# A change to a kernel

A Trainium2 kernel in raw Bass. Each change is traced through the code before it is run; then its result is given, and at the end why.

## The inputs

From the reference program:

~~~python
kernel_name = 'mk_early_fusion_embed_d1_tok_img768_r4_8785c7'
~~~

The reference program's inputs, by name, type and shape:

~~~text
x: float32 [64, 3, 224, 224]
x_txt: int32 [64, 77]
L0_tok_W: float32 [192, 768]
L0_tok_b: float32 [192]
L0_tok_class_token: float32 [192]
L0_tok_pos_emb: float32 [197, 192]
L0_txt_emb: float32 [8000, 192]
L0_txt_Wq: float32 [64, 192]
L0_txt_bq: float32 [192]
L0_txt_Wk: float32 [64, 192]
L0_txt_bk: float32 [192]
L0_txt_Wv: float32 [64, 192]
L0_txt_bv: float32 [192]
L0_txt_Wf: float32 [192, 192]
L0_txt_bf: float32 [192]
L0_txt_g1: float32 [192]
L0_txt_b1: float32 [192]
L0_txt_g2: float32 [192]
L0_txt_b2: float32 [192]
L0_attn_Wq: float32 [192, 256]
L0_attn_Wk: float32 [192, 256]
L0_attn_Wv: float32 [192, 256]
L0_attn_Wo: float32 [256, 192]
L0_attn_Wg: float32 [192, 192]
L0_ffn_ln_w: float32 [192]
L0_ffn_w_router: float32 [192, 16]
L0_ffn_wi: float32 [16, 192, 768]
L0_ffn_wo: float32 [16, 768, 192]
~~~

## The kernel

This version passes the check below. Parts that the changes do not touch are left out, as marked.

~~~python
from contextlib import ExitStack
import numpy as np
import concourse.bass as bass
from concourse import mybir
F32 = mybir.dt.float32
I32 = mybir.dt.int32
BF16 = mybir.dt.bfloat16
ALU = mybir.AluOpType
ACT = mybir.ActivationFunctionType
AX = mybir.AxisListType
ds = bass.ds
BATCH = 64
TXT = 77
IMG = 196
SEQ = 1 + IMG + TXT
D = 192
D0, D1 = 128, 64
VOCAB = 8000
PATCH = 768
KP = PATCH // 128
TH = 12
HD = D // TH
SLICE = D // 3
LAYERS = 2
HHALF = TH * TXT // 2
GATHERS = 4
FCOL = 4 * TXT
FSTEPS = BATCH // 4
BN_EPS = 1e-5
LN_EPS = 1e-5
C_OFF = (0, 99, 197)
C_LEN = (99, 98, 77)
CH = 99
NC_ = 3
PADT = C_OFF[2] + CH
KD = D // 96
AH, AD = 4, 64
DIM = AH * AD
AT0, AT1, AT2 = 0, SEQ, SEQ + (SEQ - C_OFF[1])
ATW = AT2 + C_LEN[2]
EXP = 16
CAP = 64
REGION = BATCH * CAP
TILE = 128
TILES = -(-BATCH * SEQ // TILE) + EXP
TABLE = EXP * REGION + TILE
NO_ROW = 1 << 20
ROW = 2 * D + 4
F = 768
FC = F // 128
class Chain:
    def __init__(self, engine, sem):
        self.engine, self.sem, self.base, self.n = engine, sem, 0, 0
    def step(self, instruction):
        instruction.then_inc(self.sem, 1)
        self.n += 1
    def settle(self):
        self.engine.wait_ge(self.sem, self.base + self.n)
    def enter(self, offset):
        self.outer, self.base, self.n = (self.base + self.n, self.base + self.n + offset, 0)
        self.start = self.outer
    def leave(self, per_turn, turns):
        assert self.n == per_turn, self.n
        self.base, self.n = self.start + per_turn * turns, 0
class Scope:
    def __init__(self, nc, ctx, prefix):
        self.nc, self.ctx, self.prefix = nc, ctx, prefix
    def sb(self, name, shape, dt=F32):
        return self.ctx.enter_context(self.nc.sbuf_tensor(f"{self.prefix}_{name}", shape, dt))
    def ps(self, name, shape, dt=F32):
        return self.ctx.enter_context(self.nc.psum_tensor(f"{self.prefix}_{name}", shape, dt))
    def sem(self, name):
        return self.ctx.enter_context(self.nc.semaphore(f"{self.prefix}_{name}"))
def text_phase(nc, io, txt, ident, sems):
    with ExitStack() as ctx:
        S = Scope(nc, ctx, "t")
        S.sem = lambda name: sems.sem(f"t_{name}")
# ... lines 78 to 83 left out
        rows = S.sb("rows", [TXT, 2, GATHERS, D])
# ... lines 85 to 87 left out
        wv = S.sb("wv", [128, D])
# ... lines 89 to 115 left out
        SC = 3 * TXT
# ... lines 117 to 134 left out
        PAIRS = BATCH // 2
        def cols(b, n=1):
            return ds(b * TXT, n * TXT)
        def turns(engine, layer, turn):
            n0, pair0 = layer * BATCH, layer * PAIRS
            for b in range(4):
                turn(b, n0 + b, pair0 + b // 2, b, 0)
            with engine.Fori(0, BATCH // 4 - 2) as j:
                for k in range(4):
                    turn(4 * j + 4 + k, 4 * j + (n0 + 4 + k), 2 * j + (pair0 + 2 + k // 2), k, j + 1)
            for b in range(BATCH - 4, BATCH + 3):
                turn(b, n0 + b, pair0 + b // 2, b % 4, b // 4)
        def has(b, ahead):
            return not isinstance(b, int) or 0 <= b + ahead < BATCH
        block = ctx.enter_context(nc.Block())
        LOADS = 9
        @block.sync
        def _(sp):
            sp.dma_start(ids[:], io["ids"]).then_inc(loaded, 16)
            sp.dma_start(pos[:], io["pos"]).then_inc(loaded, 16)
            sp.dma_start(wqk[:], io["wqk"]).then_inc(loaded, 16)
            sp.dma_start(qk_bias[:], io["qk_bias"]).then_inc(loaded, 16)
            sp.dma_start(wv[:], io["wv"]).then_inc(loaded, 16)
            sp.dma_start(wf[:], io["Wf"]).then_inc(loaded, 16)
            sp.dma_start(vecs[:], io["vecs"]).then_inc(loaded, 16)
            sp.wait_ge(cleared, 2)
            for par in range(2):
                sp.dma_start(hv[SLICE:SLICE + 1, par, :], io["ones"]).then_inc(loaded, 16)
# ... lines 163 to 179 left out
            def stage(b, par):
                pool.tensor_copy(hqk[:, par, :], h[:, 0, cols(b, 2)])
                pool.tensor_copy(hv[0:SLICE, par, :], h[0:D1, 1, cols(b, 2)]).then_inc(staged, 1)
            def turn(b, n, pair, k, quad):
                if k % 2 == 1 and has(b, 3):
                    pool.wait_ge(projected, pair + 1)
                    pool.wait_ge(v_projected, n + 1)
                    carry(pool, passed_pool)
                    stage(b + 3, k // 2)
                if has(b, -2):
                    add(b - 2, n - 2, pair, k % 2)
# ... lines 191 to 218 left out
        def _(act):
            act.wait_ge(loaded, 16 * LOADS)
            act.wait_ge(cleared, 4)
            def q_relu(pair, par):
                act.wait_ge(projected, pair + 1)
                for c in range(3):
                    a = act.activation(q_sb[:, par, c, :], ps_q[:, 2 * c * TXT:2 * (c + 1) * TXT], ACT.Relu,
                                       bias=qk_bias[:, 0, c:c + 1], scale=float(D) ** -0.5)
                a.then_inc(q_made, 1)
            def k_relu(pair, par):
                act.wait_ge(projected, pair + 1)
                for c in range(3):
                    a = act.activation(k_sb[:, par, c, :], ps_k[:, 2 * c * TXT:2 * (c + 1) * TXT], ACT.Relu,
                                       bias=qk_bias[:, 1, c:c + 1])
                a.then_inc(k_made, 1)
            def v_relu(n, slot):
                act.wait_ge(v_projected, n + 2)
                for i in range(2):
                    v4 = ps_q[0:TXT, i * D:(i + 1) * D].rearrange("p (g two d) -> p g two d", two=2, d=HD)
                    to = v_sb[0:TXT, slot + i, :].rearrange("p (g q d) -> p g q d", q=4, d=HD)[:, :, 0:4:3, :]
                    act.activation(to, v4, ACT.Relu).then_inc(v_made, 1)
            def exp(n, slot):
                act.wait_ge(turned, n + 1)
                act.activation(pt[0:TXT, slot, :, :].rearrange("p (f g) t -> p f (g t)", f=2), ps_pt[0:TXT, :, 0:2 * SC],
                               ACT.Exp).then_inc(exp_done, 1)
            def take_o(n, par):
                act.wait_ge(inverted, n + 1)
                if not isinstance(n, int) or n >= 2:
                    act.wait_ge(added, n - 1)
                act.activation(o_sb[:, par:1 + 2 * par, :], o_ps[:, par:1 + 2 * par, :], ACT.Copy).then_inc(o_out, 1)
            def turn(b, n, pair, k, quad):
                if k % 2 == 0 and has(b, 2):
                    k_relu(pair + 1, 1 - k // 2)
                if has(b, -1):
                    exp(n - 1, (k + 3) % 4)
                if k % 2 == 0 and has(b, 2):
                    q_relu(pair + 1, 1 - k // 2)
                if k % 2 == 1 and has(b, 1):
                    v_relu(n + 1, (k + 1) % 4)
                if has(b, -2):
                    take_o(n - 2, k % 2)
# ... lines 260 to 287 left out
        def _(pe):
# ... lines 289 to 291 left out
            with pe.Fori(0, BATCH // (2 * GATHERS)) as j:
                for par in range(2):
                    pe.wait_ge(gathered[par], GATHERS * (16 * j + 16))
                    for g in range(GATHERS):
                        pe.wait_ge(embedded, 2 * GATHERS * j + par * GATHERS + g + 1)
                        pe.transpose(ps_s[:, g % 2, 0:TXT], rows[:, par, g, 0:D0], ident[0:TXT, 0:TXT])
                        pe.transpose(ps_s[0:D1, g % 2, TXT:2 * TXT], rows[:, par, g, D0:D], ident[0:TXT, 0:TXT]).then_inc(rows_turned, 1)
            def project(pair, par):
                pe.wait_ge(staged, pair + 1)
                for c in range(3):
                    t = slice(2 * c * TXT, 2 * (c + 1) * TXT)
                    pe.matmul(ps_q[:, t], wqk[0:SLICE, c, :], hqk[0:SLICE, par, :], start=True, stop=True)
                    mm = pe.matmul(ps_k[:, t], wqk[SLICE:128, c, :], hqk[SLICE:128, par, :], start=True, stop=True)
                mm.then_inc(projected, 1)
            def project_v(par):
                for i in range(2):
                    pe.matmul(ps_q[0:TXT, i * D:(i + 1) * D], hv[:, par, i * TXT:(i + 1) * TXT], wv[:],
                              start=True, stop=True).then_inc(v_projected, 1)
            def keep_busy(n):
                for _ in range(n):
                    pe.matmul(ps_pt[:, 0, 0:2 * D], ident[:], wf[:].rearrange("p c d -> p (c d)"), start=True, stop=True)
            def scores(k):
                t = slice((k % 2) * TXT, (k % 2 + 1) * TXT)
                for c in range(3):
                    for r in range(4):
                        g = slice(32 * r, 32 * r + 32)
                        mm = pe.matmul(ps_s[0:TXT, r, c * TXT:(c + 1) * TXT], q_sb[g, k // 2, c, t], k_sb[g, k // 2, c, t],
                                       start=True, stop=True)
                mm.then_inc(scored, 1)
            def turn_scores(par):
                for c in range(3):
                    for r in range(4):
                        head = 4 * c + r
                        mm = pe.transpose(ps_pt[0:TXT, head // 6, (head % 6) * TXT:(head % 6 + 1) * TXT], lowered[0:TXT, par, r, c, :],
                                          ident[0:TXT, 0:TXT])
                mm.then_inc(turned, 1)
            def mix(k):
                def pairs(slot, which):
                    for out in (o_ps, d_ps):
                        for i in range(2):
                            for q, (b4, g) in enumerate(which):
                                left = v_sb[:, b4, 32 * (2 * g + i):32 * (2 * g + i) + 32] if out is o_ps else one_cols[:, i, :]
                                mm = pe.matmul(out[32 * q:32 * q + 32, slot, :], left, pt[:, b4, 2 * g + i, :], start=(i == 0), stop=(i == 1))
                    return mm
                mm = pairs(k % 2, [(k, g) for g in range(4)])
                if k % 2:
                    mm = pairs(2, [(b4, g) for b4 in (k - 1, k) for g in (4, 5)])
                mm.then_inc(mixed, 1)
# ... lines 340 to 372 left out
            for layer in range(LAYERS):
# ... lines 374 to 379 left out
                with pe.Fori(0, FSTEPS // 2) as j:
                    for par in range(2):
# ... lines 382 to 385 left out
                        pe.matmul(ps_s[0:D1, 2 + par, 0:FCOL], wf[:, 0, D0:D], lo, start=True, stop=False)
                        pe.matmul(ps_s[0:D1, 2 + par, 0:FCOL], wf[:, 1, D0:D], hi, start=False, stop=True).then_inc(f_ready, 1)
            with pe.Fori(0, FSTEPS // 2) as j:
                for par in range(2):
                    pe.wait_ge(y_ready, 2 * j + par + 1)
                    for k in range(4):
                        t = slice(k * TXT, (k + 1) * TXT)
                        pe.wait_ge(y_stored, 8 * j + 4 * par + k + 7)
                        pe.transpose(ps_s[0:TXT, k % 2, 0:D0], tb[:, par, 0, t], ident[:])
                        pe.transpose(ps_s[0:TXT, k % 2, D0:D], tb[0:D1, par, 1, t], ident[0:D1, 0:D1]).then_inc(y_turned, 1)
        @block.vector
        def _(dve):
# ... lines 398 to 431 left out
            def lower(n, par):
                s = ps_s[0:TXT, :, 0:SC].rearrange("p r (c t) -> p r c t", c=3)
                dve.wait_ge(scored, n + 1)
                dve.tensor_reduce(out=top[:, par, :, :], in_=s, axis=AX.X, op=ALU.max).then_inc(topped, 1)
                dve.wait_ge(topped, n + 1)
                dve.tensor_tensor(lowered[:, par, :, :, :], s, top[:, par, :, :].unsqueeze(3).to_broadcast(wide),
                                  ALU.subtract).then_inc(lower_done, 1)
            def invert(n, par):
                dve.wait_ge(mixed, n + 1)
                if not isinstance(n, int) or n >= 2:
                    dve.wait_ge(added, n - 1)
                dve.reciprocal(inv[:, par:1 + 2 * par, :], d_ps[:, par:1 + 2 * par, :]).then_inc(inverted, 1)
            def measure(quad, n):
                dve.wait_ge(added, n + 1)
                dve.bn_stats(out=stats[:, 0, ds(quad, 1), :], in_=h[:, 0, cols(4 * quad, 4)])
                dve.bn_stats(out=stats[0:D1, 1, ds(quad, 1), :], in_=h[0:D1, 1, cols(4 * quad, 4)]).then_inc(z_ready, 1)
            def turn(b, n, pair, k, quad):
                if has(b, 0):
                    lower(n, k % 2)
                if has(b, -2):
                    invert(n - 2, k % 2)
                if k == 2 and has(b, -6):
                    measure(quad - 1, n - 3)
            def affine(aff, count, which, n, ready):
                dve.bn_aggr(out=mv[:, 0, :], in_=stats[:, 0, 0:count, :].rearrange("p n s -> p (n s)"))
                ch.step(dve.bn_aggr(out=mv[0:D1, 1, :], in_=stats[0:D1, 1, 0:count, :].rearrange("p n s -> p (n s)")))
                ch.settle()
                dve.tensor_scalar(var_eps[:], mv[:, :, 1], BN_EPS, None, ALU.add).then_inc(var_ready, 1)
                dve.wait_ge(rstd_ready, n)
                ch.step(dve.tensor_tensor(aff[:, 0, :], vecs[:, which, :], rstd[:], ALU.mult))
                ch.settle()
                ch.step(dve.tensor_tensor(shift[:], mv[:, :, 0], aff[:, 0, :], ALU.mult))
                ch.settle()
                dve.tensor_tensor(aff[:, 1, :], vecs[:, which + 1, :], shift[:], ALU.subtract).then_inc(ready, 1)
# ... lines 466 to 491 left out
                    dve.wait_ge(y_turned, b + 1)
                    dve.tensor_copy(txt[:, ds(b, 1), :], ps_s[0:TXT, par, 0:D]).then_inc(y_stored, 1)
def carry(engine, sem):
    engine.sem_inc(sem, 1)
def fusion_phase(nc, io, out, txt, ident, rows_dram, table_dram, run, sems):
    with ExitStack() as ctx:
        S = Scope(nc, ctx, "f")
        S.sem = lambda name: sems.sem(f"f_{name}")
        xk = S.sb("patches", [128, 2, KP, 2 * CH])
        wt = S.sb("w_tok", [128, KP, D])
        posb = S.sb("pos_bias", [CH, 2, D])
        bias = S.sb("bias", [CH, 2, D])
        wq = S.sb("wq", [128, KD, DIM])
        wk = S.sb("wk", [128, KD, DIM])
        wv = S.sb("wv", [128, KD, DIM])
        wg = S.sb("wg", [128, KD, D])
        wo = S.sb("wo", [128, DIM // 128, D])
        wr = S.sb("wr", [128, KD, EXP])
        lnw = S.sb("lnw", [CH, D])
        mask = S.sb("mask", [CH, ATW])
        tri = S.sb("tri", [CH, CH], BF16)
        ones = S.sb("ones", [CH, CH], BF16)
        rank = S.sb("rank", [CH, NC_, EXP])
        minus_half = S.sb("minus_half", [CH, NC_])
        pad_ids = S.sb("pad_ids", [128, TABLE // 128], I32)
        tid = S.sb("tid", [CH, NC_])
        tid_i = S.sb("tid_i", [CH, 2, NC_], I32)
        h = S.sb("h", [CH, 4, NC_, D])
        st1, st2 = S.sb("st1", [CH, NC_, 6]), S.sb("st2", [CH, NC_, 6])
        mv1, mv2 = S.sb("mv1", [CH, NC_, 2]), S.sb("mv2", [CH, NC_, 2])
        ve1, ve2 = S.sb("ve1", [CH, NC_]), S.sb("ve2", [CH, NC_])
        rs1, rs2, rms = S.sb("rs1", [CH, NC_]), S.sb("rs2", [CH, NC_]), S.sb("rms", [CH, NC_])
        ms1, ms2, ms3 = (S.sb(n, [CH, NC_]) for n in ("ms1", "ms2", "ms3"))
        ln = S.sb("ln", [CH, NC_, D])
        xT = S.sb("xT", [128, 2, KD, PADT])
        e_sb = S.sb("e", [128, 4, SEQ])
        r_sb = S.sb("r", [128, 4, SEQ])
        qk = S.sb("qk", [128, 2, 4, PADT])
        va = S.sb("va", [128, 2, NC_, AH, AD + 1])
        th = S.sb("th", [CH, 2, NC_, D])
        at = S.sb("at", [128, AH, ATW])
        den, rden = S.sb("den", [CH, NC_, AH]), S.sb("rden", [CH, NC_, AH])
        o = S.sb("o", [CH, NC_, AH, AD])
        oT = S.sb("oT", [128, 2, PADT])
        gated = S.sb("gated", [CH, NC_, D])
        ln2 = S.sb("ln2", [CH, NC_, D])
        rt = S.sb("rt", [CH, 2, NC_, ROW])
        nT = S.sb("nT", [128, KD, PADT])
        best = S.sb("best", [CH, NC_])
        eq, less, ex = (S.sb(n, [CH, NC_, EXP]) for n in ("eq", "less", "ex"))
        esum = S.sb("esum", [CH, NC_])
        ranked = S.sb("ranked", [CH, NC_, EXP])
        first = S.sb("first", [CH, NC_])
        hot = S.sb("hot", [CH, NC_, EXP], BF16)
        at_cum, at_run = S.sb("at_cum", [CH, NC_, EXP]), S.sb("at_run", [CH, NC_, EXP])
        prio, place, over = (S.sb(n, [CH, NC_]) for n in ("prio", "place", "over"))
        slot0 = S.sb("slot0", [CH, NC_])
        slot = S.sb("slot", [CH, 2, NC_], I32)
        ob = S.sb("ob", [CH, 2, NC_, D])
        B = [S.ps(f"bank{n}", [128, 512]) for n in range(8)]
# ... lines 552 to 564 left out
        LOADS = 12
        MADE = 14
        def turns(engine, turn):
            for i in range(8):
                turn(i, i % 4, True, i >= 1, i >= 2, i >= 3, i >= 4)
            with engine.Fori(0, BATCH // 4 - 3) as j:
                for k in range(4):
                    turn(4 * j + 8 + k, k, True, True, True, True, True)
            for i in range(BATCH - 4, BATCH + 4):
                turn(i, i % 4, i < BATCH, i - 1 < BATCH, i - 2 < BATCH, i - 3 < BATCH, True)
# ... lines 575 to 578 left out
        def _(sp):
# ... lines 580 to 584 left out
            sp.dma_start(wo[:], io["a_wo"].rearrange("(k p) n -> p k n", p=128)).then_inc(loaded, 16)
            sp.dma_start(wr[:], io["w_router"]).then_inc(loaded, 16)
            sp.dma_start(lnw[:], io["ln_w"].partition_broadcast(CH)).then_inc(loaded, 16)
            sp.dma_start(mask[:], io["mask"]).then_inc(loaded, 16)
# ... lines 589 to 591 left out
            def load_patches(b, p2):
                sp.wait_ge(tok_done, b + 1)
                carry(sp, passed_sp)
                sp.dma_start(xk[:, p2, :, :].rearrange("p k t -> p (k t)"),
                             io["patches"][ds(b, 1), :, :].rearrange("b p n -> (b p) n")).then_inc(xk_in[p2], 16)
            def store_rows(b, q):
                sp.wait_ge(ob_ready, b + 1)
                carry(sp, passed_sp)
                for n in range(NC_):
                    rows = slice(0, C_LEN[n])
                    sp.dma_start(rows_v[ds(b, 1), C_OFF[n]:C_OFF[n] + C_LEN[n], :].rearrange("b t n -> (b t) n"),
                                 rt[rows, q, n, :]).then_inc(rows_out[q], 16)
                    sp.dma_start(out[ds(b, 1), C_OFF[n]:C_OFF[n] + C_LEN[n], :].rearrange("b t n -> (b t) n"),
                                 ob[rows, q, n, :]).then_inc(rows_out[q], 16)
            LAG = 5
            for b in range(LAG + 1):
# ... lines 608 to 619 left out
        def _(pool):
# ... lines 621 to 627 left out
            pool.memset(ones[:], 1.0).then_inc(made, 1)
            pool.iota(tid[:], [[CH, NC_]], base=0, channel_multiplier=1, allow_small_or_imprecise_dtypes=True).then_inc(made, 1)
            pool.wait_ge(made, MADE)
            pool.wait_ge(loaded, 16 * LOADS)
            pool.wait_ge(filled, 16)
            ch = Chain(pool, pool_chain)
            def turn(i, p4, a, b1, b2, c, d):
# ... lines 635 to 654 left out
                if d:
                    pool.wait_ge(slots_ready, i - 2)
                    carry(pool, passed_pool)
                    for n in range(NC_):
                        rows = slice(0, C_LEN[n])
                        pool.indirect_dma_start(
                            out=table_dram, out_offset=bass.IndirectOffsetOnAxis(ap=slot[rows, p2, n:n + 1], axis=0),
                            in_=tid_i[rows, p2, n:n + 1], in_offset=None,
                            bounds_check=EXP * REGION - 1, oob_is_err=False).then_inc(slots_out[p2], 16)
                if c:
                    q = 1 - p2
# ... lines 666 to 672 left out
            PER = 4
# ... lines 674 to 687 left out
        def _(act):
            act.wait_ge(made, MADE)
            def turn(i, p4, a, b1, b2, c, d):
                p2 = p4 % 2
                if a:
                    if not isinstance(i, int) or i >= 4:
                        act.wait_ge(l_ready, i - 3)
                        act.wait_ge(base_ready, i - 3)
                    act.activation(h[0:TXT, p4, 2, :], txt[:, ds(i, 1), :].rearrange("p b n -> p (b n)"), ACT.Copy).then_inc(text_ready, 1)
                if b1:
                    q = 1 - p2
                    for n in range(4):
                        act.wait_ge(qk_done, 4 * (i - 1) + n + 1)
                        act.wait_ge(fm, 4 * (i - 1) + n + 1)
                        act.activation(e_sb[:, n, :], B[3 + n][:, 0:SEQ], ACT.Exp)
                        act.activation(r_sb[:, n, :], B[3 + n][:, 0:SEQ], ACT.Relu).then_inc(qk_read, 1)
                if c:
                    act.wait_ge(nT_turned, i - 2)
                    act.activation(nT[0:96, 0, 0:SEQ], B[1][0:96, 0:SEQ], ACT.Copy)
                    act.activation(nT[0:96, 1, 0:SEQ], B[2][0:96, 0:SEQ], ACT.Copy).then_inc(nT_ready, 1)
                if b1:
                    act.wait_ge(vg_done, 4 * (i - 1) + 1)
                    act.activation(va[0:CH, q, 0:2, :, 0:AD], B[3][0:CH, :].rearrange("p (c h e) -> p c h e", c=2, h=AH), ACT.Copy).then_inc(vg_ready, 1)
                    act.wait_ge(vg_done, 4 * (i - 1) + 2)
                    act.activation(va[0:CH, q, 2, :, 0:AD], B[4][0:CH, 0:DIM].rearrange("p (h e) -> p h e", h=AH), ACT.Copy).then_inc(vg_ready, 1)
                    act.wait_ge(vg_done, 4 * (i - 1) + 3)
                    act.activation(th[:, q, 0:2, :], B[5][0:CH, 0:2 * D].rearrange("p (c n) -> p c n", c=2), ACT.Tanh, scale=0.5).then_inc(vg_ready, 1)
                    act.wait_ge(vg_done, 4 * (i - 1) + 4)
                    act.activation(th[:, q, 2, :], B[6][0:CH, 0:D], ACT.Tanh, scale=0.5).then_inc(vg_ready, 1)
                if a:
                    act.wait_ge(xT_turned, i + 1)
                    act.activation(xT[0:96, p2, 0, 0:SEQ], B[1][0:96, 0:SEQ], ACT.Copy).then_inc(xT_lo, 1)
                if b2:
                    act.wait_ge(oT_turned, i - 1)
                    act.activation(oT[:, 0, 0:SEQ], B[1][:, 0:SEQ], ACT.Copy).then_inc(oT_ready, 1)
                if c:
                    act.wait_ge(ex_in, i - 2)
                    act.activation(ex[:], less[:], ACT.Exp).then_inc(ex_ready, 1)
            turns(act, turn)
        @block.tensor
        def _(pe):
            pe.wait_ge(loaded, 16 * LOADS)
            pe.wait_ge(made, MADE)
            pe.sem_inc(tok_done, 2)
            def tokens(i, p2, part):
                if part == 0:
                    pe.wait_ge(h_ready, i + 1)
                    pe.wait_ge(xk_in[p2], 16 * ((i - p2) // 2) + 16 if isinstance(i, int) else 8 * (i - p2) + 16)
                n, runs = ((0, range(0, KP // 2)), (0, range(KP // 2, KP)), (1, range(KP)))[part]
                for k in runs:
                    mm = pe.matmul(B[0][0:CH, n * D:(n + 1) * D], xk[:, p2, k, n * CH:(n + 1) * CH], wt[:, k, :],
                                   start=(k == 0), stop=(k == KP - 1))
                if part == 2:
                    mm.then_inc(tok_done, 1)
            def turned(source):
                for k in range(KD):
                    for n in range(NC_):
                        mm = pe.transpose(B[1 + k][0:96, C_OFF[n]:C_OFF[n] + C_LEN[n]],
                                          source[0:C_LEN[n], n, 96 * k:96 * k + 96], ident[0:C_LEN[n], 0:C_LEN[n]])
                return mm
            def attend(m, p2, projected):
                pe.wait_ge(fm, 4 * m + 8)
                for g in range(2):
                    for part in range(2):
                        for r in range(2):
                            n = 4 * g + 2 * part + r
                            bank = B[3 + n % 4]
                            if n >= 4:
                                pe.wait_ge(masked, 8 * m + n - 3)
                            elif projected:
                                pe.wait_ge(qk_read, 4 * (m + 1) + n + 1)
                            kh = qk[AD * r:AD * r + AD, p2, 2 + g, :]
                            qh = qk[AD * r:AD * r + AD, p2, g, :]
                            if part == 0:
                                mm = pe.matmul(bank[0:CH, 0:SEQ], kh[:, 0:CH], qh[:, 0:SEQ], start=True, stop=True)
                            else:
                                w1 = SEQ - C_OFF[1]
                                pe.matmul(bank[0:CH, 0:w1], kh[:, C_OFF[1]:C_OFF[1] + CH], qh[:, C_OFF[1]:SEQ], start=True, stop=True)
                                mm = pe.matmul(bank[0:CH, w1:w1 + C_LEN[2]], kh[:, C_OFF[2]:PADT], qh[:, C_OFF[2]:SEQ],
                                               start=True, stop=True)
                            mm.then_inc(at_done, 1)
            def queries_keys(m, p2, attended, finished):
                pe.wait_ge(xT_lo, m + 1)
                pe.wait_ge(xT_hi, m + 1)
                if finished:
                    pe.wait_ge(h2_ready, m - 1)
                elif attended:
                    pe.wait_ge(vg_ready, 4 * m)
                for n, (w, c) in enumerate(((wq, 0), (wq, 1), (wk, 0), (wk, 1))):
                    for k in range(KD):
                        mm = pe.matmul(B[3 + n][:, 0:SEQ], w[:, k, 128 * c:128 * c + 128], xT[:, p2, k, 0:SEQ],
                                       start=(k == 0), stop=(k == KD - 1))
                    mm.then_inc(qk_done, 1)
            def values_gate(m, p2, attended):
                for n, (w, width, chunks) in enumerate(((wv, DIM, (0, 1)), (wv, DIM, (2,)), (wg, D, (0, 1)), (wg, D, (2,)))):
                    if attended:
                        pe.wait_ge(masked, 8 * (m - 1) + n + 5)
                    else:
                        pe.wait_ge(qk_read, 4 * m + n + 1)
                    for c, cc in enumerate(chunks):
                        for k in range(KD):
                            mm = pe.matmul(B[3 + n][0:CH, c * width:(c + 1) * width], xT[:, p2, k, C_OFF[cc]:C_OFF[cc] + CH], w[:, k, :],
                                           start=(k == 0), stop=(k == KD - 1))
                    mm.then_inc(vg_done, 1)
            def numerators(m, p2, projected):
                pe.wait_ge(masked, 8 * m + 8)
                if not projected:
                    pe.wait_ge(vg_ready, 4 * m + 4)
                for n in range(NC_):
                    if projected:
                        pe.wait_ge(vg_ready, 4 * m + 5 + n)
                    for hh in range(AH):
                        for jj in range(n + 1):
                            at0 = (AT0, AT1, AT2)[jj] + C_OFF[n] - C_OFF[jj]
                            mm = pe.matmul(B[3 + n][0:C_LEN[n], hh * (AD + 1):(hh + 1) * (AD + 1)],
                                           at[:, hh, at0:at0 + C_LEN[n]], va[:, p2, jj, hh, :],
                                           start=(jj == 0), stop=(jj == n))
                    mm.then_inc(num_done, 1)
            def counts(m):
                pe.wait_ge(hot_ready, m + 1)
                for n in range(NC_):
                    for jj in range(n + 1):
                        w = tri if jj == n else ones
                        pe.matmul(B[7][0:CH, n * EXP:(n + 1) * EXP], w[0:C_LEN[jj], :], hot[0:C_LEN[jj], jj, :],
                                  start=(jj == 0), stop=(jj == n))
                for jj in range(NC_):
                    mm = pe.matmul(B[7][0:CH, NC_ * EXP:(NC_ + 1) * EXP], ones[0:C_LEN[jj], :], hot[0:C_LEN[jj], jj, :],
                                   start=(jj == 0), stop=(jj == NC_ - 1))
                mm.then_inc(cum_done, 1)
            def turn(i, p4, a, b1, b2, c, d):
# ... lines 818 to 838 left out
                if c:
                    pe.wait_ge(nT_ready, i - 2)
                    pe.wait_ge(slots_ready, i - 2)
                    for n in range(NC_):
# ... lines 843 to 851 left out
                if b2:
                    pe.wait_ge(o_ready, i - 1)
                    if a:
                        pe.wait_ge(xT_lo, i + 1)
                        pe.wait_ge(xT_hi, i + 1)
                    for k in range(2):
                        for n in range(NC_):
# ... lines 859 to 877 left out
        def _(dve):
# ... lines 879 to 892 left out
            def turn(i, p4, a, b1, b2, c, d):
                p2 = p4 % 2
                q2 = 1 - p2
                hc = (p4 + 1) % 4
                def masks(first):
                    for n in range(first, first + 4):
                        hh, part = 2 * (n // 4) + n % 2, (n % 4) // 2
                        dve.wait_ge(at_done, 8 * (i - 2) + n + 1)
                        lo, hi = (AT0, AT1) if part == 0 else (AT1, ATW)
                        dve.tensor_tensor(at[0:CH, hh, lo:hi], B[3 + n % 4][0:CH, 0:hi - lo], mask[:, lo:hi], ALU.mult).then_inc(masked, 1)
                if c:
                    dve.wait_ge(h2_ready, i - 2)
# ... lines 905 to 939 left out
                if b1:
                    for n in range(4):
                        dve.wait_ge(qk_read, 4 * (i - 1) + n + 1)
                        dve.scalar_tensor_tensor(out=qk[:, q2, n, 0:SEQ], in0=e_sb[:, n, :], scalar=1.0, in1=r_sb[:, n, :],
                                                 op0=ALU.min, op1=ALU.add).then_inc(fm, 1)
                if b2:
                    masks(0)
                if c:
                    dve.wait_ge(l_ready, i - 2)
                    dve.wait_ge(rms_ready, i - 2)
                    if not isinstance(i, int) or i >= 5:
                        dve.wait_ge(rows_out[q2], 48 * (i - 3 - (1 - p2)) if not isinstance(i, int) else 96 * ((i - 3) // 2))
                    for n in range(NC_):
                        mm = dve.scalar_tensor_tensor(out=rt[:, q2, n, 0:D], in0=ln2[:, n, :], scalar=rms[:, n:n + 1],
# ... lines 954 to 957 left out
                if d:
# ... lines 959 to 973 left out
                    if not isinstance(i, int) or i >= 6:
                        dve.wait_ge(slots_out[p2], 24 * (i - 4 - p2) if not isinstance(i, int) else 48 * ((i - 4) // 2))
                    dve.tensor_copy(tid_i[:, p2, :], tid[:])
                    dve.tensor_tensor(slot[:, p2, :], slot0[:], over[:], ALU.add).then_inc(slots_ready, 1)
# ... lines 978 to 984 left out
                if b2:
                    for n in range(NC_):
                        dve.wait_ge(num_done, 3 * (i - 2) + n + 1)
                        num = B[3 + n][0:C_LEN[n], 0:AH * (AD + 1)].rearrange("p (h e) -> p h e", h=AH)
                        ch.step(dve.tensor_scalar(den[0:C_LEN[n], n, :], num[:, :, AD], 1e-6, None, ALU.max))
                        ch.settle()
                        ch.step(dve.reciprocal(rden[0:C_LEN[n], n, :], den[0:C_LEN[n], n, :]))
                        ch.settle()
                        mm = dve.tensor_tensor(o[0:C_LEN[n], n, :, :], num[:, :, 0:AD],
                                               rden[0:C_LEN[n], n, :].unsqueeze(2).to_broadcast([C_LEN[n], AH, AD]), ALU.mult)
                    mm.then_inc(o_ready, 1)
                if a:
                    dve.wait_ge(xT_turned, i + 1)
                    dve.tensor_copy(xT[0:96, p2, 1, 0:SEQ], B[2][0:96, 0:SEQ]).then_inc(xT_hi, 1)
                if b2:
                    dve.wait_ge(oT_turned, i - 1)
                    dve.tensor_copy(oT[:, 1, 0:SEQ], B[2][:, 0:SEQ]).then_inc(oT_high, 1)
                if c:
                    lg = B[7][0:CH, 0:NC_ * EXP].rearrange("p (c e) -> p c e", c=NC_)
                    wide = [CH, NC_, EXP]
                    dve.wait_ge(lg_done, i - 2)
                    ch.step(dve.tensor_reduce(out=best[:], in_=lg, axis=AX.X, op=ALU.max))
                    ch.settle()
                    dve.tensor_tensor(less[:], lg, best[:].unsqueeze(2).to_broadcast(wide), ALU.subtract).then_inc(ex_in, 1)
                    ch.step(dve.tensor_tensor(eq[:], lg, best[:].unsqueeze(2).to_broadcast(wide), ALU.is_equal))
                    ch.settle()
                    ch.step(dve.tensor_tensor(ranked[:], eq[:], rank[:], ALU.mult))
                    ch.settle()
                    ch.step(dve.tensor_reduce(out=first[:], in_=ranked[:], axis=AX.X, op=ALU.max))
                    ch.settle()
                    dve.tensor_tensor(hot[:], rank[:], first[:].unsqueeze(2).to_broadcast(wide), ALU.is_equal).then_inc(hot_ready, 1)
                    dve.wait_ge(ex_ready, i - 2)
                    ch.step(dve.tensor_reduce(out=esum[:], in_=ex[:], axis=AX.X, op=ALU.add))
# ... lines 1018 to 1028 left out
            PER = 21
# ... lines 1030 to 1041 left out
def moe_phase(nc, io, out, ident, rows_dram, table_dram, run, sems):
    with ExitStack() as ctx:
        S = Scope(nc, ctx, "m")
        S.sem = lambda name: sems.sem(f"m_{name}")
# ... lines 1046 to 1059 left out
        NB = 9
        AHEAD = 5
        NW = 3
        idt = S.sb("ids", [TILE, NB], I32)
        g = S.sb("rows", [TILE, NB, ROW])
# ... lines 1065 to 1072 left out
        FH = F // 2
        HC = FC // 2
# ... lines 1075 to 1082 left out
        GRP = TILES // NB
# ... lines 1084 to 1091 left out
            def load_ids(t, p, before):
                off = sp.value_load(offs_i[0:1, ds(t, 1)], min_val=0, max_val=EXP * REGION)
                if before is not None:
                    sp.wait_ge(rows_out[p], 16 * before)
                    carry(sp, passed_sp)
                sp.dma_start(idt[:, p:p + 1], table_dram[ds(off, TILE), :]).then_inc(ids_in[p], 16)
# ... lines 1098 to 1112 left out
        def _(pool):
            pool.memset(g[:], 0.0).then_inc(made, 1)
            pool.wait_ge(made, 1)
            def gather(t, j, p):
                pool.wait_ge(ids_in[p], 16 * j + 16)
                if not isinstance(t, int) or t >= NB:
                    pool.wait_ge(finished, t - NB + 1)
                carry(pool, passed_pool)
                pool.indirect_dma_start(
                    out=g[:, p, :], out_offset=None, in_=rows_dram,
                    in_offset=bass.IndirectOffsetOnAxis(ap=idt[:, p:p + 1], axis=0),
                    bounds_check=BATCH * SEQ - 1, oob_is_err=False).then_inc(rows_in[p], 16)
            def scatter(t, p):
                pool.wait_ge(finished, t + 1)
                carry(pool, passed_pool)
                pool.indirect_dma_start(
                    out=out.rearrange("b t n -> (b t) n"), out_offset=bass.IndirectOffsetOnAxis(ap=idt[:, p:p + 1], axis=0),
                    in_=ob[:, p, :], in_offset=None,
                    bounds_check=BATCH * SEQ - 1, oob_is_err=False).then_inc(rows_out[p], 16)
            def nine(j):
                for p in range(NB):
                    gather(NB * j + p + AHEAD, j + (p + AHEAD) // NB, (p + AHEAD) % NB)
                    scatter(NB * j + p, p)
# ... lines 1136 to 1148 left out
        def _(act):
            act.wait_ge(tiles_ready, 1)
            def load_up(t, w):
                e = act.value_load(expert_i[0:1, ds(t, 1)], min_val=0, max_val=EXP - 1)
                act.dma_start(wi[:, w, :], io["wi"][ds(e, 1), :, :].rearrange("e p f -> (e p) f")).then_inc(w_in[w], 16)
            def relu(t, par):
                act.wait_ge(up_done, t + 1)
                act.activation(hidT[:, par, 0:HC, :], ps_u[0][:, 0:FH].rearrange("p (f t) -> p f t", f=HC), ACT.Relu).then_inc(hT_lo, 1)
            def x_copy(t):
                act.wait_ge(x_turned, t + 1)
                act.activation(xa[:], ps_x[0][:, 0:TILE], ACT.Copy).then_inc(xa_ready, 1)
            for w in range(NW):
                load_up(w, w)
# ... lines 1162 to 1165 left out
            def cycle(t, k):
                relu(t + 1, (k + 1) % 2)
                load_up(t + 1 + NW, (k + 1) % NW)
                x_copy(t + 2)
# ... lines 1170 to 1179 left out
        def _(pe):
            pe.wait_ge(loaded, 16)
            pe.wait_ge(tiles_ready, 1)
            def turn_x(t, j, p):
                pe.wait_ge(rows_in[p], 16 * j + 16)
                pe.transpose(ps_x[0][:, 0:TILE], g[:, p, 0:D0], ident[:])
                pe.transpose(ps_x[1][0:D1, 0:TILE], g[:, p, D0:D], ident[:]).then_inc(x_turned, 1)
            def up(t, j, w, seen):
                pe.wait_ge(w_in[w], 16 * seen)
# ... lines 1189 to 1203 left out
            def down(t, par):
                e = pe.value_load(expert_i[0:1, ds(t, 1)], min_val=0, max_val=EXP - 1)
                pe.wait_ge(hT_lo, t + 1)
                pe.wait_ge(hT_hi, t + 1)
                if not isinstance(t, int) or t >= 1:
                    pe.wait_ge(finished, t)
                for f in range(FC):
                    mm = pe.matmul(ps_y[:, 0:D], hidT[:, par, f, :], wo[:, ds(e, 1), f, :].rearrange("p e n -> p (e n)"),
                                   start=(f == 0), stop=(f == FC - 1))
                mm.then_inc(y_done, 1)
            def cycle(t, j, k):
                up(t + 1, j, (k + 1) % NW, 6 * j + (k + 1) // NW + 1)
                turn_x(t + 2, 2 * j + (k + 2) // NB, (k + 2) % NB)
                down(t, k % 2)
# ... lines 1218 to 1267 left out
            def relu(t, par):
                dve.wait_ge(up_done, t + 1)
                dve.tensor_scalar(hidT[:, par, HC:FC, :], ps_u[1][:, 0:FH].rearrange("p (f t) -> p f t", f=HC), 0.0, None,
                                  ALU.max).then_inc(hT_hi, 1)
            def x_copy(t):
                dve.wait_ge(x_turned, t + 1)
                dve.tensor_copy(xr[0:D1, :], ps_x[1][0:D1, 0:TILE])
                dve.tensor_copy(xr[D1:128, :], ps_x[1][0:D1, 0:TILE]).then_inc(xr_ready, 1)
            def finish(t, p, before):
                dve.wait_ge(y_done, t + 1)
                if before is not None:
                    dve.wait_ge(rows_out[p], 16 * before)
                dve.scalar_tensor_tensor(out=ob[:, p, :], in0=ps_y[:, 0:D], scalar=g[:, p, 2 * D:2 * D + 1], in1=g[:, p, D:2 * D],
                                         op0=ALU.mult, op1=ALU.add).then_inc(finished, 1)
# ... lines 1282 to 1284 left out
            def cycle(t, k, before):
                relu(t + 1, 1 - k % 2)
                x_copy(t + 2)
                finish(t, k % NB, before)
# ... lines 1289 to 1299 left out
def build(nc, io, out):
    with ExitStack() as ctx:
        S = Scope(nc, ctx, "g")
        rows_dram = nc.dram_tensor("token_rows", [BATCH * SEQ, ROW], F32, kind="Internal").ap()
        table_dram = nc.dram_tensor("expert_table", [TABLE, 1], I32, kind="Internal").ap()
        ident = S.sb("ident", [128, 128])
        run = S.sb("run", [CH, EXP])
        made = S.sem("made")
        with nc.Block() as block:
            @block.gpsimd
            def _(pool):
                pool.memset(ident[:], 0.0).then_inc(made, 1)
                pool.wait_ge(made, 1)
                pool.affine_select(out=ident[:], in_=ident[:], compare_op=ALU.not_equal, fill=1.0, base=0,
                                   pattern=[[-1, 128]], channel_multiplier=1).then_inc(made, 1)
                pool.wait_ge(made, 2)
# ... lines 1316 to 1320 left out
def layout(inputs):
# ... lines 1322 to 1349 left out
    r["vecs"] = vecs
    r["ones"] = np.ones((1, 2 * TXT), f)
    G, P = 14, 16
    x = a["x"].reshape(BATCH, 3, G, P, G, P).transpose(0, 1, 3, 5, 2, 4).reshape(BATCH, KP, 128, IMG)
    patches = np.zeros((BATCH, 128, KP, 2 * CH), f)
    patches[:, :, :, 1:1 + IMG] = x.transpose(0, 2, 1, 3)
    r["patches"] = patches.reshape(BATCH, 128, KP * 2 * CH)
    r["w_tok"] = a["L0_tok_W"].T.reshape(KP, 128, D).transpose(1, 0, 2)
    pe = np.zeros((2 * CH, D), f)
    pe[0:1 + IMG] = a["L0_tok_pos_emb"]
    r["pos_emb"] = pe.reshape(2, CH, D).transpose(1, 0, 2)
    tb = np.zeros((2 * CH, D), f)
    tb[0] = a["L0_tok_class_token"]
    tb[1:1 + IMG] = a["L0_tok_b"]
    r["tok_bias"] = tb.reshape(2, CH, D).transpose(1, 0, 2)
    for n, w in (("a_wq", "L0_attn_Wq"), ("a_wk", "L0_attn_Wk"), ("a_wv", "L0_attn_Wv"), ("a_wg", "L0_attn_Wg"),
                 ("w_router", "L0_ffn_w_router")):
        r[n] = np.zeros((128, KD, a[w].shape[1]), f)
        r[n][0:96] = a[w].reshape(KD, 96, -1).transpose(1, 0, 2)
    r["a_wo"] = a["L0_attn_Wo"]
    r["ln_w"] = a["L0_ffn_ln_w"]
    s, t = np.arange(CH)[:, None], np.arange(SEQ)[None, :]
    r["mask"] = np.concatenate([(t[:, o:] >= s + o) & (s < n) for o, n in zip(C_OFF, C_LEN)], axis=1).astype(f)
    r["rank"] = np.broadcast_to(np.arange(EXP, 0, -1, dtype=f), (CH, NC_, EXP))
    r["below"] = np.tril(np.ones((EXP, EXP), f))[None]
    r["tnum"] = np.arange(TILES, dtype=f)[None]
    wi, wo = a["L0_ffn_wi"], a["L0_ffn_wo"]
    tail = wi[:, D0:D].reshape(EXP, D1, 2, F // 2).transpose(0, 2, 1, 3).reshape(EXP, 128, F // 2)
    r["wi"] = np.concatenate([wi[:, 0:D0], tail], axis=2)
    r["wo"] = wo.reshape(EXP, FC, 128, D).transpose(2, 0, 1, 3)
    return {k: np.ascontiguousarray(v) for k, v in r.items()}
def kernel(**inputs):
    from concourse import bacc
    from concourse.bass_utils import run_bass_kernel_spmd as run
    nc = bacc.Bacc("TRN2", target_bir_lowering=False, num_devices=1)
    arrays = layout(inputs)
    io = {k: nc.dram_tensor(f"in_{k}", v.shape, mybir.dt.from_np(v.dtype), kind="ExternalInput").ap()
          for k, v in arrays.items()}
    out = nc.dram_tensor("out", [BATCH, SEQ, D], F32, kind="ExternalOutput").ap()
    build(nc, io, out)
    r = run(nc, [{f"in_{k}": v for k, v in arrays.items()}], core_ids=[0])
    return r.results[0]["out"]
~~~

## The check

Each version is built for the chip and then run in the instruction-level simulator with its race detector on. The run must end, and the outputs must be finite and agree with the reference within bounds. A version can fail by a data race, a semaphore race, a deadlock, NaN or inf, wrong values, a read of memory that it has not written, or a refusal by the build. The simulator fills memory that was never written with NaN and refuses most reads of bytes that still belong to an earlier tile.

## Change 1, to the kernel above

~~~diff
--- before.py
+++ after.py
@@ -501,12 +501,12 @@
         wt = S.sb("w_tok", [128, KP, D])
         posb = S.sb("pos_bias", [CH, 2, D])
         bias = S.sb("bias", [CH, 2, D])
-        wq = S.sb("wq", [128, KD, DIM])
-        wk = S.sb("wk", [128, KD, DIM])
-        wv = S.sb("wv", [128, KD, DIM])
-        wg = S.sb("wg", [128, KD, D])
+        wq = S.sb("wq", [128, 2, DIM])
+        wk = S.sb("wk", [128, 2, DIM])
+        wv = S.sb("wv", [128, 2, DIM])
+        wg = S.sb("wg", [128, 2, D])
         wo = S.sb("wo", [128, DIM // 128, D])
-        wr = S.sb("wr", [128, KD, EXP])
+        wr = S.sb("wr", [128, 2, EXP])
         lnw = S.sb("lnw", [CH, D])
         mask = S.sb("mask", [CH, ATW])
         tri = S.sb("tri", [CH, CH], BF16)
@@ -523,7 +523,7 @@
         rs1, rs2, rms = S.sb("rs1", [CH, NC_]), S.sb("rs2", [CH, NC_]), S.sb("rms", [CH, NC_])
         ms1, ms2, ms3 = (S.sb(n, [CH, NC_]) for n in ("ms1", "ms2", "ms3"))
         ln = S.sb("ln", [CH, NC_, D])
-        xT = S.sb("xT", [128, 2, KD, PADT])
+        xT = S.sb("xT", [128, 2, 2, PADT])
         e_sb = S.sb("e", [128, 4, SEQ])
         r_sb = S.sb("r", [128, 4, SEQ])
         qk = S.sb("qk", [128, 2, 4, PADT])
@@ -536,7 +536,7 @@
         gated = S.sb("gated", [CH, NC_, D])
         ln2 = S.sb("ln2", [CH, NC_, D])
         rt = S.sb("rt", [CH, 2, NC_, ROW])
-        nT = S.sb("nT", [128, KD, PADT])
+        nT = S.sb("nT", [128, 2, PADT])
         best = S.sb("best", [CH, NC_])
         eq, less, ex = (S.sb(n, [CH, NC_, EXP]) for n in ("eq", "less", "ex"))
         esum = S.sb("esum", [CH, NC_])
@@ -703,8 +703,8 @@
                         act.activation(r_sb[:, n, :], B[3 + n][:, 0:SEQ], ACT.Relu).then_inc(qk_read, 1)
                 if c:
                     act.wait_ge(nT_turned, i - 2)
-                    act.activation(nT[0:96, 0, 0:SEQ], B[1][0:96, 0:SEQ], ACT.Copy)
-                    act.activation(nT[0:96, 1, 0:SEQ], B[2][0:96, 0:SEQ], ACT.Copy).then_inc(nT_ready, 1)
+                    act.activation(nT[:, 0, 0:SEQ], B[1][:, 0:SEQ], ACT.Copy)
+                    act.activation(nT[0:D1, 1, 0:SEQ], B[2][0:D1, 0:SEQ], ACT.Copy).then_inc(nT_ready, 1)
                 if b1:
                     act.wait_ge(vg_done, 4 * (i - 1) + 1)
                     act.activation(va[0:CH, q, 0:2, :, 0:AD], B[3][0:CH, :].rearrange("p (c h e) -> p c h e", c=2, h=AH), ACT.Copy).then_inc(vg_ready, 1)
@@ -716,7 +716,8 @@
                     act.activation(th[:, q, 2, :], B[6][0:CH, 0:D], ACT.Tanh, scale=0.5).then_inc(vg_ready, 1)
                 if a:
                     act.wait_ge(xT_turned, i + 1)
-                    act.activation(xT[0:96, p2, 0, 0:SEQ], B[1][0:96, 0:SEQ], ACT.Copy).then_inc(xT_lo, 1)
+                    act.activation(xT[0:D1, p2, 1, 0:SEQ], B[2][0:D1, 0:SEQ], ACT.Copy)
+                    act.activation(xT[D1:128, p2, 1, 0:SEQ], B[2][0:D1, 0:SEQ], ACT.Copy).then_inc(xT_hi, 1)
                 if b2:
                     act.wait_ge(oT_turned, i - 1)
                     act.activation(oT[:, 0, 0:SEQ], B[1][:, 0:SEQ], ACT.Copy).then_inc(oT_ready, 1)
@@ -740,10 +741,10 @@
                 if part == 2:
                     mm.then_inc(tok_done, 1)
             def turned(source):
-                for k in range(KD):
-                    for n in range(NC_):
-                        mm = pe.transpose(B[1 + k][0:96, C_OFF[n]:C_OFF[n] + C_LEN[n]],
-                                          source[0:C_LEN[n], n, 96 * k:96 * k + 96], ident[0:C_LEN[n], 0:C_LEN[n]])
+                for n in range(NC_):
+                    rows, to = slice(0, C_LEN[n]), slice(C_OFF[n], C_OFF[n] + C_LEN[n])
+                    pe.transpose(B[1][:, to], source[rows, n, 0:D0], ident[rows, rows])
+                    mm = pe.transpose(B[2][0:D1, to], source[rows, n, D0:D], ident[rows, rows])
                 return mm
             def attend(m, p2, projected):
                 pe.wait_ge(fm, 4 * m + 8)
@@ -773,22 +774,35 @@
                     pe.wait_ge(h2_ready, m - 1)
                 elif attended:
                     pe.wait_ge(vg_ready, 4 * m)
-                for n, (w, c) in enumerate(((wq, 0), (wq, 1), (wk, 0), (wk, 1))):
-                    for k in range(KD):
-                        mm = pe.matmul(B[3 + n][:, 0:SEQ], w[:, k, 128 * c:128 * c + 128], xT[:, p2, k, 0:SEQ],
-                                       start=(k == 0), stop=(k == KD - 1))
-                    mm.then_inc(qk_done, 1)
+                for w, first in ((wq, 0), (wk, 2)):
+                    for c in range(2):
+                        pe.matmul(B[3 + first + c][:, 0:SEQ], w[:, 0, 128 * c:128 * c + 128], xT[:, p2, 0, 0:SEQ],
+                                  start=True, stop=False, skip_group_check=True)
+                    for c in range(2):
+                        rows = slice(D1 * c, D1 * c + D1)
+                        pe.matmul(B[3 + first + c][:, 0:SEQ], w[rows, 1, 128 * c:128 * c + 128], xT[rows, p2, 1, 0:SEQ],
+                                  start=False, stop=True, skip_group_check=True).then_inc(qk_done, 1)
             def values_gate(m, p2, attended):
-                for n, (w, width, chunks) in enumerate(((wv, DIM, (0, 1)), (wv, DIM, (2,)), (wg, D, (0, 1)), (wg, D, (2,)))):
-                    if attended:
-                        pe.wait_ge(masked, 8 * (m - 1) + n + 5)
-                    else:
-                        pe.wait_ge(qk_read, 4 * m + n + 1)
-                    for c, cc in enumerate(chunks):
-                        for k in range(KD):
-                            mm = pe.matmul(B[3 + n][0:CH, c * width:(c + 1) * width], xT[:, p2, k, C_OFF[cc]:C_OFF[cc] + CH], w[:, k, :],
-                                           start=(k == 0), stop=(k == KD - 1))
-                    mm.then_inc(vg_done, 1)
+                parts = [(0, 0, wv, DIM, 0), (0, DIM, wv, DIM, 1), (1, 0, wv, DIM, 2), (2, 0, wg, D, 0), (2, D, wg, D, 1), (3, 0, wg, D, 2)]
+                def part(j, level, rows, start):
+                    bank, col, w, width, cc = parts[j]
+                    return pe.matmul(B[3 + bank][0:CH, col:col + width], xT[rows, p2, level, C_OFF[cc]:C_OFF[cc] + CH], w[rows, level, :],
+                                     start=start, stop=(level == 1), skip_group_check=True)
+                for j in range(6):
+                    bank, col = parts[j][0:2]
+                    if col == 0:
+                        if attended:
+                            pe.wait_ge(masked, 8 * (m - 1) + bank + 5)
+                        else:
+                            pe.wait_ge(qk_read, 4 * m + bank + 1)
+                    part(j, 0, slice(0, 128), col == 0)
+                low, high = slice(0, D1), slice(D1, 128)
+                part(0, 1, low, False)
+                part(3, 1, high, False)
+                part(1, 1, low, False).then_inc(vg_done, 1)
+                part(4, 1, high, False)
+                part(2, 1, low, False).then_inc(vg_done, 1)
+                part(5, 1, high, False).then_inc(vg_done, 2)
             def numerators(m, p2, projected):
                 pe.wait_ge(masked, 8 * m + 8)
                 if not projected:
@@ -995,7 +1009,7 @@
                     mm.then_inc(o_ready, 1)
                 if a:
                     dve.wait_ge(xT_turned, i + 1)
-                    dve.tensor_copy(xT[0:96, p2, 1, 0:SEQ], B[2][0:96, 0:SEQ]).then_inc(xT_hi, 1)
+                    dve.tensor_copy(xT[:, p2, 0, 0:SEQ], B[1][:, 0:SEQ]).then_inc(xT_lo, 1)
                 if b2:
                     dve.wait_ge(oT_turned, i - 1)
                     dve.tensor_copy(oT[:, 1, 0:SEQ], B[2][:, 0:SEQ]).then_inc(oT_high, 1)
@@ -1364,8 +1378,10 @@
     r["tok_bias"] = tb.reshape(2, CH, D).transpose(1, 0, 2)
     for n, w in (("a_wq", "L0_attn_Wq"), ("a_wk", "L0_attn_Wk"), ("a_wv", "L0_attn_Wv"), ("a_wg", "L0_attn_Wg"),
                  ("w_router", "L0_ffn_w_router")):
-        r[n] = np.zeros((128, KD, a[w].shape[1]), f)
-        r[n][0:96] = a[w].reshape(KD, 96, -1).transpose(1, 0, 2)
+        r[n] = np.zeros((128, 2, a[w].shape[1]), f)
+        r[n][:, 0], r[n][0:D1, 1] = a[w][0:D0], a[w][D0:D]
+        if n != "w_router":
+            r[n][D1:128, 1] = a[w][D0:D]
     r["a_wo"] = a["L0_attn_Wo"]
     r["ln_w"] = a["L0_ffn_ln_w"]
     s, t = np.arange(CH)[:, None], np.arange(SEQ)[None, :]
~~~

### Trace

**Step 1. The hunks.**
- Weight tiles, `xT`, `nT`: `KD` becomes literal 2 in the shapes. `KD = D // 96 = 2`, so no byte changes.
- ACT `c`: `nT` level 0 takes 128 rows of B[1], level 1 takes 64 rows of B[2].
- ACT `a`: now copies B[2][0:64] into `xT` level 1 twice (rows 0:64 and 64:128) and increments `xT_hi`.
- `turned`: transposes split 128 + 64 instead of 96 + 96.
- `queries_keys`: full-row level 0, then 64-row level 1 on alternate halves; banks 3 to 6, `qk_done`.
- `values_gate`: six parts over banks 3 to 6, with `vg_done` incremented 1, 1, 2.
- DVE `a`: copies B[1] into `xT` level 0 and increments `xT_lo`.
- `layout`: rows 0:128 at level 0, rows 128:192 at level 1, duplicated to partitions 64:128 except for the router.

**Step 2. Weight arrays.** `r[n][:, 0], r[n][0:D1, 1] = a[w][0:D0], a[w][D0:D]` fills [128, N] and [64, N]. For q, k, v and g the copy in rows 64:128 is present; for the router those rows stay zero. The DRAM shapes match the tiles. Closed by `r[n][D1:128, 1] = a[w][D0:D]`.

**Step 3. Transposes.** For n=0: in [99,128], out B[1][0:128, 0:99], identity [99,99]; then in [99,64], out B[2][0:64, 0:99]. For n=2: 77 rows, columns 197:274. Output partitions equal input columns each time, and 274 fp32 is 1096 bytes, inside a bank. The returned `mm` is the last transpose. PE matmuls complete in program order, as the Trainium skill's TensorE page says, so the caller's increment covers all six.

**Step 4. The `xT` copies and the swap of signals.** DVE waits `xT_turned >= i+1`, writes all 128 rows of level 0 and increments `xT_lo`. ACT makes the same wait, writes two halves and increments `xT_hi` on the second. Is the first half covered by that increment? ACT is a strict FIFO, and `PE` reads only after the second copy's completion. Moving from PSUM partitions 0:64 to SBUF 64:128 uses aligned starts, and ACT may read PSUM. Each semaphore still gets one increment per image from one engine.

Could a reader wait on only one of the two? The printed waits in `queries_keys` are `xT_lo, m + 1` and `xT_hi, m + 1`; before the oT transposes into B[1] and B[2] both are waited on again under `if a`. So neither swapped reader can still be in its bank when PE overwrites it. Neither copy gained a wait, so the swap makes no cycle.

**Step 5. Pad columns of `xT`.** Chunk 2 reads columns 197:296, while the copies fill 0:274. Who writes 274:296? The earlier `values_gate` read `xT[:, p2, k, 197:296]` on all 128 partitions, for both k and both p2, and no copy wrote those columns. An initial fill must exist over exactly the bytes that the new low and high slices read. Columns 0:274 are now fully written by the copies.

**Step 6. `queries_keys`.** For wq: B3 full, start; B4 full, start; then B3 from rows 0:64 with start=False, B4 from rows 64:128 with start=False. Each start clears its own bank only, so both second matmuls accumulate. Sum: rows 0:128 plus 128:192, once each. Increments come in order B3, B4, B5, B6, matching ACT's `4 * (i - 1) + n + 1` on `B[3 + n]`.

Do two row tiles meet in one bank? The PSUM page warns that nothing orders that. Low goes to B3, high to B4; then B5 and B6. The preceding full-row matmuls overlap both row groups. No pair of disjoint row tiles shares a bank. A 64-row operand at partition 64 is the form `attend` uses with r=1, and both operands start at 64.

**Step 7. `values_gate`, accumulation bits.** Part 0 (B3 columns 0:256) starts; part 1 (B3 columns 256:512) has `start = col == 0` False. Does part 1 add onto stale data? By the PSUM page, `first_mm` clears the bits of the whole 2 KiB bank in the quadrants written. M is 99, hence four quadrants, the same for part 1. Its bits are clear, so it overwrites and sets them. Part 4 in B5, columns 192:384, stands likewise after part 3. Parts 2 and 5 start their own banks. No second start falls in any bank, so level 1 accumulates everywhere. Interleaving is declared by `skip_group_check=True`.

**Step 8. Level 1 order and counts.** p0 low B3, p3 high B5, p1 low B3, p4 high B5, p2 low B4, p5 high B6. Low tiles use B3 and B4, high tiles B5 and B6: never a shared bank. `vg_done`: after p1, 4m+1 with B3 complete; after p2, 4m+2 with B4 complete; after p5, 4m+4 with B5 and B6 complete. ACT's wait for +3 reads B5, whose p4 precedes p5. The total stays 4 per image, so m=0 ends at 4, m=1 at 8, m=63 at 256. The increment of 2 on a matmul is new: the Trainium skill's overview says compute semaphores increment by 1, but that describes the usual amount and no printed line shows a refusal.

**Step 9. Deadlock.** All four bank waits now precede the first `vg_done`. Does a later one depend on an earlier `vg_done`? Attended: `masked` 8(m-1)+5 to +8 come from one `masks` loop over n=4..7, which waits only on `at_done`; `attend` issues all eight inside one call. For m=1: masked 5, 6, 7, 8. Not attended: `qk_read` 4m+1 to 4m+4, a four-trip ACT loop before ACT's first `vg_done` wait; it needs `fm`, which DVE increments. None needs `vg_done`, so no cycle arises.

**Step 10. WAR on banks.** Each bank's first write still follows its own wait through `if col == 0`. The later writers (`numerators`, the next `queries_keys`) wait on `vg_ready`, whose increments are unchanged.

**Step 11. Router operand.** `nT` level 1 rows 64:96 were written by the old copy and now are not. The router matmul (lines 843 to 851) and the initial fills (621 to 627) are left out. If the contraction spans 128 rows, `wr` is zero in rows 64:128, and finite `nT` there gives the right sum; NaN there would not. A 96-row read would lose rows 96:128 of level 0. The zero padding of `w_router` to 128 fits a full contraction over a zeroed `nT`, but the printed lines do not settle it.

**Step 12. Weighing.** No fault follows from a printed line. The riskiest new access is part 1's start=False write into fresh columns of B3, closed by `part(j, 0, slice(0, 128), col == 0)` on part 0, which clears that bank. The remaining doubt is the unseen fill of `nT` rows 64:96. The forecast is a pass.

Verdict before the run: it passes the check (chance of passing: 83 in 100).

### Result

The version passed the check. It also gave the right result on a Trainium2 chip.

## Why change 1 passed

A near version failed with a data race:

~~~text
PsumBankConflict: PSUM bank conflict (core 0): PE WRITE(f_bank5) and the earlier PE WRITE(f_bank5) both use PSUM bank 5, partitions 0-31, and nothing orders them: the earlier instruction is PE instruction #7108 and engine PE is only synchronized with PE instructions through #7098. PSUM collision: two Tensor Engine matmuls from different row tiles (stationary operands at SBUF partitions 64 and 0, tiling mode 64x128) write the same PSUM bank quadrant (partitions 0-98 and 0-98) without ordering. The PE array runs different row tiles of one tiling mode concurrently; on trn2 this is NRT error 1004 (PSUM_COLLISION) at 4 or more fp32 columns per matmul and silently wrong sums at 1-2 columns.
[cut]
~~~

From that version to this one:

~~~diff
--- before.py
+++ after.py
@@ -799,9 +799,9 @@
                 low, high = slice(0, D1), slice(D1, 128)
                 part(0, 1, low, False)
-                part(2, 1, high, False)
-                part(1, 1, low, False).then_inc(vg_done, 2)
                 part(3, 1, high, False)
-                part(4, 1, low, False).then_inc(vg_done, 1)
-                part(5, 1, high, False).then_inc(vg_done, 1)
+                part(1, 1, low, False).then_inc(vg_done, 1)
+                part(4, 1, high, False)
+                part(2, 1, low, False).then_inc(vg_done, 1)
+                part(5, 1, high, False).then_inc(vg_done, 2)
             def numerators(m, p2, projected):
                 pe.wait_ge(masked, 8 * m + 8)
~~~

The change splits each contraction of `queries_keys` and `values_gate` into a 128-row part and a 64-row part, and places the 64-row part on stationary operands at partition 0 or 64, which are different row tiles. The place most likely to break is the second half of `values_gate`, where two parts share a bank: parts 0 and 1 write `B[3]`, and parts 3 and 4 write `B[5]`.

The near version issued `part(3, 1, high, False)` and then `part(4, 1, low, False)`. Both write `B[5]`, with stationary operands at partitions 64 and 0. That fits the message: `f_bank5`, PE write against PE write, "stationary operands at SBUF partitions 64 and 0". The message names the bank and the row tiles but not the parts; the pair is likely parts 3 and 4, the only ones of the six that write bank 5.

The passing order makes part 4 `high` as well, so `B[5]` takes high tiles only, `B[3]` and `B[4]` low only, and `B[6]` high only. The rule is in the PSUM skill page and in the message: different row tiles of one tiling mode must not write one bank quadrant unordered.

Part 1 starts with False and is safe because part 0's start cleared the whole bank's bits, by the same page. The `vg_done` total stays 4 per image.

The trace in hindsight. Step 8 decided it: it assigned low tiles to B3 and B4 and high tiles to B5 and B6, which is what the near version breaks. Step 7 closed the accumulation bits correctly.

One statement is false. Step 10 says "the next `queries_keys`" waits "on `vg_ready`". It does so only under `elif attended`; when `finished` holds, it waits on `h2_ready, m - 1` instead.

Step 5 rested on an unseen initial fill, and step 11 on the left-out router matmul and fill. The pass settles both for this version's runs, and the chip run also gave the right result. The result also settles that an increment of 2 on a matmul was accepted, which step 8 left open.

To carry over. When a matmul's contraction is split so that stationary operands start at partitions 0 and 64, list the bank of every 64-row matmul in issue order, and check that low and high row tiles never write the same bank quadrant without ordering.
